# A change to a kernel

A Trainium2 kernel in raw Bass. Each change is traced through the code before it is run; then its result is given, and at the end why.

## The inputs

From the reference program:

~~~python
kernel_name = 'mk_hybrid_d1_jaxref_r4_1fb269'
~~~

The reference program's inputs, by name, type and shape:

~~~text
L0_attn_a_x: float32 [2, 2048, 256]
L0_attn_a_WQ: float32 [256, 256]
L0_attn_a_bQ: float32 [256]
L0_attn_a_WK: float32 [256, 256]
L0_attn_a_bK: float32 [256]
L0_attn_a_WV: float32 [256, 256]
L0_attn_a_bV: float32 [256]
L0_attn_a_WO: float32 [256, 256]
L0_attn_a_bO: float32 [256]
L0_attn_a_WQr: float32 [16, 16]
L0_attn_a_WKr: float32 [16, 16]
L0_attn_b_A_log: float32 [256, 16]
L0_attn_b_D_param: float32 [256]
L0_attn_b_W_bc: float32 [256, 32]
L0_attn_b_W_dt: float32 [256, 64]
L0_attn_b_W_dtproj: float32 [64, 256]
L0_attn_b_b_dtproj: float32 [256]
L0_ffn_router_w: float32 [64, 256]
L0_ffn_w_gate: float32 [64, 256, 192]
L0_ffn_w_up: float32 [64, 256, 192]
L0_ffn_w_down: float32 [64, 192, 256]
L0_ffn_ws_gate_up: float32 [256, 384]
L0_ffn_ws_down: float32 [192, 256]
~~~

## The kernel

This version passes the check below. Parts that the changes do not touch are left out, as marked.

~~~python
from contextlib import ExitStack
import numpy as np
import concourse.bass as bass
from concourse import mybir
F32 = mybir.dt.float32
BF16 = mybir.dt.bfloat16
I32 = mybir.dt.int32
U32 = mybir.dt.uint32
ALU = mybir.AluOpType
ACT = mybir.ActivationFunctionType
AX = mybir.AxisListType
P = 128
BATCH, SEQ, D = 2, 2048, 256
TOK = BATCH * SEQ
TILES = TOK // P
DC = D // P
HEADS, DK = 16, 16
GT = 4
GROUP = GT * P
GROUPS = TOK // GROUP
# ... lines 21 to 23 left out
BANK = 512
EXPERTS, TOP, CAP, FF = 64, 8, 128, 192
FC, FP = 2, 96
ROW = D + EXPERTS
NEG = -3.0e38
SPARE = TOK
# ... lines 30 to 34 left out
class Mem:
# ... lines 36 to 39 left out
    def sb(self, name, shape, dt=F32):
        return self.ctx.enter_context(self.nc.sbuf_tensor(f"{self.tag}_{name}", shape, dt))
    def ps(self, name, shape, dt=F32):
        return self.ctx.enter_context(self.nc.psum_tensor(f"{self.tag}_{name}", shape, dt))
    def sem(self, name):
        self.sems.append(self.nc.alloc_semaphore(f"{self.tag}_{name}"))
        return self.sems[-1]
    def clear(self):
        if self.sems:
            self.nc.clear_and_free_semaphores(self.sems)
            self.nc.all_engine_barrier()
class Chain:
    def __init__(self, eng, sem, start=0):
        self.eng, self.sem, self.start, self.n = eng, sem, start, 0
# ... lines 54 to 56 left out
    def settle(self):
        self.eng.wait_ge(self.sem, v(self.start + self.n))
class Step:
    def __init__(self, eng, turn, a=1, b=0, held=None):
        self.eng, self.turn, self.a, self.b = eng, turn, a, b
# ... lines 62 to 75 left out
def early(n, k):
    return isinstance(n, int) and n < k
def turns(eng, body, count, ring, first, last):
    assert (last - first) % ring == 0 and first >= 1
    for n in range(first):
        body(n, n % ring, n // ring, count - 1 - n)
    with eng.Fori(0, (last - first) // ring) as i:
        at = Step(eng, i)
        for n in range(first, first + ring):
            body(at * ring + n, n % ring, at + n // ring, count - last)
    for n in range(last, count):
        body(n, n % ring, n // ring, count - 1 - n)
def tile_of(x_sb, t):
    return x_sb[:, bass.ds(t, 1), :].rearrange("p a d -> p (a d)")
def make_identity(eng, tile, done, value):
    eng.memset(tile, 0.0).then_inc(done, 1)
    eng.wait_ge(done, value + 1)
    n = tile.shape[1]
    eng.affine_select(out=tile, in_=tile, compare_op=ALU.not_equal, fill=1.0, base=0,
                      pattern=[[-1, n]], channel_multiplier=1).then_inc(done, 1)
def layer_norm_stats(dve, own, rows, stats, mom, var_ready):
    for j, x in enumerate(rows):
# ... lines 98 to 103 left out
    own(dve.tensor_tensor(mom[:, 3, :], mom[:, 1, :], mom[:, 1, :], ALU.mult))
    own(dve.tensor_scalar(mom[:, 4, :], mom[:, 0, :], 0.5, None, ALU.mult))
    own(dve.tensor_scalar(mom[:, 2, :], mom[:, 2, :], 1.0 / D, LN_EPS, ALU.mult, ALU.add))
    own.settle()
    dve.scalar_tensor_tensor(out=mom[:, 5, :], in0=mom[:, 3, :], scalar=0.25, in1=mom[:, 2, :],
# ... lines 109 to 119 stand in the diff
        bf = m.sb("bf", [P, 2, DC])
        bv = m.sb("bv", [P, D])
        stats = m.sb("stats", [P, GT, 6])
        mom = m.sb("mom", [P, 6, GT])
        mhalf = m.sb("mhalf", [P, GT])
        rstd = m.sb("rstd", [P, GT])
        xn = m.sb("xn", [P, GT, D])
        xnT = m.sb("xnT", [P, 2, DC, GROUP])
# ... lines 128 to 141 stand in the diff
        wf_done = m.sem("wf_done")
        wf_out = m.sem("wf_out")
        dve_own = m.sem("dve_own")
# ... lines 145 to 157 left out
        stored = [m.sem(f"stored{s}") for s in range(2)]
        block = ctx.enter_context(nc.Block())
        weights = {"q": io["WQ"], "k": io["WK"], "v": io["WV"]}
# ... lines 161 to 171 stand in the diff
                    sp.wait_ge(parts_ready, v(n * 4 + (j + 1)))
                    side, c2 = (q_dram, k_dram)[j // 2], j % 2
                    dst = side.rearrange("a (b r) n -> r a b n", b=BATCH)
                    sp.dma_start(dst[c2 * P:(c2 + 1) * P, :, bass.ds(b, 1), bass.ds(col, GROUP)]
                                 .rearrange("r a b n -> r a (b n)"), parts[:, s, j, :, :]).then_inc(stored[s], 16)
            turns(sp, group, GROUPS, 2, FIRST, LAST)
            for q in range(2):
                sp.wait_ge(stored[q], 16 * 4 * GROUPS // 2)
        @block.gpsimd
        def _(pool):
            make_identity(pool, ident[:, :], consts, 0)
# ... lines 183 to 189 stand in the diff
            def group(n, s, turn, ahead):
                if ahead:
                    rstd_of(n + 1)
                for j in range(4):
                    pool.wait_ge(part1_ready, v(n * 4 + (j + 1)))
                    pool.tensor_tensor(parts[:, s, j, 2, :], rest[:, j % 2, :], parts[:, s, j, 1, :],
                                       ALU.subtract).then_inc(parts_ready, 1)
            rstd_of(0)
            turns(pool, group, GROUPS, 2, FIRST, LAST)
# ... lines 199 to 219 stand in the diff
                    act.wait_ge(v_done, v(n * 2 - 2))
                act.activation(xnT[:, s, :, :], pT[:, :, :], ACT.Copy).then_inc(xnT_ready, 1)
            def group(n, s, turn, ahead):
                for j in range(4):
                    act.wait_ge(qk_done, v(n * 4 + (j + 1)))
                    if j >= 2 or not early(n, 1):
                        act.wait_ge(rest_ready, v(n * 4 + (j - 1)))
                    act.activation(full[:, j % 2, :], pQK[:, j, :], ACT.Identity,
                                   bias=bf[:, j // 2, j % 2:j % 2 + 1]).then_inc(full_ready, 1)
                    if not early(n, 2):
                        act.wait_ge(stored[s], v(turn * 64))
                    act.activation(parts[:, s, j, 0, :], pQK[:, j, :], ACT.Identity,
                                   bias=bf[:, j // 2, j % 2:j % 2 + 1]).then_inc(part0_ready, 1)
                if ahead:
# ... lines 234 to 258 stand in the diff
                if not early(n, 1):
                    dve.wait_ge(turned, v(n))
                for j in range(GT):
                    dve.tensor_scalar(xn[:, j, :], rows[j], mom[:, 4, j:j + 1], rstd[:, j:j + 1],
                                      ALU.subtract, ALU.mult).then_inc(xn_ready, 1)
            def group(n, s, turn, ahead):
                if ahead:
                    norm(n + 1)
                for j in range(4):
                    dve.wait_ge(part0_ready, v(n * 4 + (j + 1)))
                    dve.wait_ge(full_ready, v(n * 4 + (j + 1)))
                    if j >= 2 or not early(n, 1):
                        dve.wait_ge(parts_ready, v(n * 4 + (j - 1)))
                    dve.tensor_tensor(rest[:, j % 2, :], full[:, j % 2, :], parts[:, s, j, 0, :],
                                      ALU.subtract).then_inc(rest_ready, 1)
                    dve.wait_ge(rest_ready, v(n * 4 + (j + 1)))
                    dve.tensor_copy(parts[:, s, j, 1, :], rest[:, j % 2, :]).then_inc(part1_ready, 1)
                b = v(n) // QC
                for j in range(2):
                    dve.wait_ge(v_done, v(n * 2 + (j + 1)))
                    kt = (v(n) % QC) * GT + 2 * j
                    dst = v_sb[:, bass.ds(b, 1), :, bass.ds(kt, 2), :]
                    dve.tensor_tensor(dst.rearrange("p b h t d -> p (b h) t d"),
                                      pV[:, j, :].rearrange("p (t h d) -> p h t d", t=2, h=HEADS),
                                      bv[:, :].rearrange("p (h a d) -> p h a d", h=HEADS, a=1)
# ... lines 284 to 314 stand in the diff
                    pe.wait_ge(xnT_ready, v(n))
                for c in range(DC):
                    for j in range(GT):
                        t = pe.transpose(pT[:, c, j * P:(j + 1) * P], xn[:, j, c * P:(c + 1) * P], ident[:, :])
                t.then_inc(turned, 1)
            def group(n, s, turn, ahead):
                pe.wait_ge(xnT_ready, v(n + 1))
                for j in range(4):
                    side, c2 = "qk"[j // 2], j % 2
                    if not early(n, 1):
                        pe.wait_ge(part0_ready, v(n * 4 + (j - 3)))
                    for c in range(DC):
                        t = pe.matmul(pQK[:, j, :], wf[side][:, c, c2 * P:(c2 + 1) * P], xnT[:, s, c, :],
                                      start=(c == 0), stop=(c == DC - 1))
                    t.then_inc(qk_done, 1)
                if ahead:
                    turn_group(n + 1)
                for j in range(2):
                    if not early(n, 1):
                        pe.wait_ge(v_out, v(n * 2 + (j - 1)))
                    for q in range(2 * j, 2 * j + 2):
                        for c in range(DC):
                            t = pe.matmul(pV[:, j, (q % 2) * D:(q % 2 + 1) * D], xnT[:, s, c, q * P:(q + 1) * P],
# ... lines 338 to 345 stand in the diff
    HALF = 8
    GR = STEPS // HALF
    LEAD = KT
    LOADS = 2 * len(Q_PARTS)
    FIRST, LAST = 1, NH - 4
    assert (LAST - FIRST) % SLOTS == 0 and STEPS % SLOTS == 1
    with ExitStack() as ctx:
# ... lines 353 to 355 left out
        vh = [m.sb(f"vh{s}", [P, KT, DK + 1]) for s in range(SLOTS)]
# ... lines 357 to 359 left out
        nm = m.sb("nm", [P, SHIFT_ROWS, KT], BF16)
        nmT = m.sb("nmT", [SHIFT_ROWS * KT, P], BF16)
        identb = m.sb("identb", [P, P], BF16)
# ... lines 363 to 368 stand in the diff
        pO = m.ps("pO", [P, BANK])
        O = pO[:, 0:KT * (DK + 1)].rearrange("p (t c d) -> p t c d", c=QC, d=DK + 1)
        NT = pO[0:SHIFT_ROWS * KT, 384:384 + P]
        qk_in = [m.sem(f"qk_in{s}") for s in range(SLOTS)]
        shift_in = [m.sem(f"shift_in{s}") for s in range(SLOTS)]
        consts = m.sem("consts")
# ... lines 375 to 384 left out
        nm_hi = m.sem("nm_hi")
        nm_ready = m.sem("nm_ready")
        nm_turned = m.sem("nm_turned")
# ... lines 388 to 393 stand in the diff
                head(n, n % SLOTS, n // SLOTS, NH - 1 - n)
            with eng.Fori(0, (last - first) // SLOTS) as i:
                at = Step(eng, i)
# ... lines 397 to 400 left out
        def start(n):
            return isinstance(n, int) and n == 0
        @block.sync
        def _(sp):
            def load(n, s):
                for side, tile, sel in ((q_dram, qs[s], Q_PARTS), (k_dram, ks[s], K_PARTS)):
                    for r, part in enumerate(sel):
                        sp.dma_start(tile[DK * r:DK * r + DK, :],
                                     side[part, bass.ds(v(n * DK), DK), :]).then_inc(qk_in[s], 16)
# ... lines 410 to 414 left out
            def head(n, s, turn, ahead):
                if ahead >= 2:
                    if not start(n):
                        sp.wait_ge(summed, v(GR * n - 1))
# ... lines 419 to 431 stand in the diff
                pool.affine_select(out=comb[:, c, :], in_=comb[:, c, :], compare_op=ALU.not_equal, fill=1.0,
                                   base=-32 * c, pattern=[[-1, DK + 1]], channel_multiplier=1).then_inc(consts, 1)
            for s in range(SLOTS):
# ... lines 435 to 437 left out
                pool.memset(vh[s][:, :, DK:DK + 1], 1.0).then_inc(consts, 1)
            pool.wait_ge(consts, 7 + 2 * SLOTS)
            def fetch(n, s):
                src = v_sb[:, :, :, :, :].rearrange("p b h t d -> p (b h) t d")[:, bass.ds(v(n), 1), :, :]
                pool.tensor_copy(vh[s][:, :, 0:DK], src.rearrange("p n t d -> p (n t) d")).then_inc(v_in, 1)
# ... lines 443 to 451 left out
        def _(act):
# ... lines 453 to 457 left out
            def head(n, s, turn, ahead):
                for g in range(GR):
                    if not (start(n) and g < 2):
                        act.wait_ge(summed, v(GR * n + g - 1))
                    for j in range(HALF):
# ... lines 463 to 466 left out
                        act.activation(probs[:, k % (2 * HALF), :], pS[:, (s + k) % 3, :], ACT.Exp,
                                       scale=float(DK) ** -0.5).then_inc(expd, 1)
# ... lines 469 to 471 left out
        def _(dve):
# ... lines 473 to 478 left out
            def negate(n, s):
# ... lines 480 to 483 left out
                dve.tensor_scalar(nm[:, 0, :], mx[:, :], -1.0, None, ALU.mult).then_inc(nm_hi, 1)
                dve.wait_ge(nm_hi, v(n + 1))
                dve.scalar_tensor_tensor(out=nm[:, 1, :], in0=mx[:, :], scalar=-1.0, in1=nm[:, 0, :],
                                         op0=ALU.mult, op1=ALU.subtract).then_inc(nm_ready, 1)
# ... lines 488 to 492 left out
            def normalise(n):
# ... lines 494 to 498 left out
                dve.tensor_tensor(dst.rearrange("p n (c t) d -> p (n c) t d", c=QC),
                                  O[:, :, :, 0:DK].rearrange("p t c d -> p c t d"),
                                  rden[:, :, :].rearrange("p c (t a) -> p c t a", a=1).to_broadcast([P, QC, GT, DK]),
                                  ALU.mult).then_inc(normed, 1)
# ... lines 503 to 525 left out
        def _(pe):
# ... lines 527 to 544 left out
            def values(n, s, g, half):
# ... lines 546 to 551 left out
                for j in range(QC * half, QC * half + QC):
                    t, c = (HALF * g + j) // QC, j % QC
                    mm = pe.matmul(pA[32 * c:32 * c + DK + 1, :], vh[s][:, t, :],
# ... lines 555 to 608 left out
        rows = m.sb("rows", [P, 2, GT, D])
        aT = m.sb("aT", [P, 2, DC, GROUP])
        pT = m.ps("pT", [P, DC, BANK])
        pO = m.ps("pO", [P, 2, BANK])
        w_in = m.sem("w_in")
# ... lines 614 to 640 left out
            def group(n, s, turn, ahead):
                act.wait_ge(turned, v(n + 1))
                if not early(n, 2):
                    act.wait_ge(made, v(n * 2 - 2))
                act.activation(aT[:, s, :, :], pT[:, :, :], ACT.Copy).then_inc(aT_ready, 1)
                if ahead >= 2:
                    stage(n + 2, s)
# ... lines 648 to 652 left out
            def group(n, s, turn, ahead):
                for j in range(2):
                    dve.wait_ge(made, v(n * 2 + (j + 1)))
                    dve.wait_ge(biased, v(n + 1))
                    pair = x_sb[:, bass.ds(v(n * GT) + 2 * j, 2), :]
                    dve.tensor_tensor(pair, pair, pO[:, j, :].rearrange("p (t d) -> p t d", t=2), ALU.add)\
                       .then_inc(added, 1)
# ... lines 660 to 672 left out
            def group(n, s, turn, ahead):
                if ahead:
                    turn_group(n + 1, (s + 1) % 2)
                pe.wait_ge(aT_ready, v(n + 1))
                for j in range(2):
                    if not early(n, 1):
                        pe.wait_ge(added, v(n * 2 + (j - 1)))
                    for t in range(2):
                        for c in range(DC):
                            at = (2 * j + t) * P
                            mm = pe.matmul(pO[:, j, t * D:(t + 1) * D], aT[:, s, c, at:at + P], wo[:, c, :],
                                           start=(c == 0), stop=(c == DC - 1))
                    mm.then_inc(made, 1)
            turn_group(0, 0)
            turns(pe, group, GROUPS, 2, 2, GROUPS - 2)
def phase_route(nc, io, tag, x_sb, ident, table, order, xnT_all):
    G = 4
    N = TILES // G
    HT = TILES // 2
    with ExitStack() as ctx:
# ... lines 693 to 701 left out
        rows = m.sb("rows", [P, 2, G, ROW])
# ... lines 703 to 714 left out
        pT = m.ps("pT", [P, DC, BANK])
        pL = m.ps("pL", [P, 2, BANK])
        pV = m.ps("pV", [P, BANK])
        VT = pV[:, 0:2 * P]
        w_in = m.sem("w_in")
        consts = m.sem("consts")
# ... lines 721 to 733 left out
        weights = m.sem("weights")
# ... lines 735 to 740 left out
        FIRST, LAST = 2, N - 2
# ... lines 742 to 745 left out
            def group(n, s, turn, ahead):
                sp.wait_ge(weights, v(n + 1))
                for h in range(2):
                    sp.dma_start(dst[:, h, bass.ds(v(n * 2), 2), :], rows[:, s, 2 * h:2 * h + 2, :])\
                      .then_inc(stored[s], 16)
# ... lines 751 to 757 left out
            def group(n, s, turn, ahead):
                pool.wait_ge(var_ready, v(n + 1))
                pool.tensor_tensor(rstd[:, :], mom[:, 5, :], mhalf[:, :], ALU.pow).then_inc(rstd_ready, 1)
# ... lines 761 to 769 left out
            def group(n, s, turn, ahead):
                if ahead:
                    copy_xnT(n + 1)
                act.wait_ge(lg_less, v(n + 1))
                if not early(n, 1):
                    act.wait_ge(weights, v(n))
                act.activation(ex[:, :, :], less[:, :, :], ACT.Exp).then_inc(exp_ready, 1)
# ... lines 777 to 855 left out
        def _(pe):
            pe.wait_ge(w_in, 16)
            for c in range(DC):
                mm = pe.transpose(pT[:, c, 0:EXPERTS], rw[:, c * P:(c + 1) * P], ident[0:EXPERTS, 0:EXPERTS])
            mm.then_inc(rw_turned, 1)
            pe.wait_ge(rwT_ready, 1)
            def turn_group(n, s):
# ... lines 863 to 865 left out
                for c in range(DC):
                    for q in range(G):
                        mm = pe.transpose(pT[:, c, q * P:(q + 1) * P], rows[:, s, q, c * P:(c + 1) * P], ident[:, :])
                mm.then_inc(turned, 1)
            def logits_of(n, s):
# ... lines 871 to 873 left out
                for q in range(G):
                    for c in range(DC):
                        mm = pe.matmul(pL[:, s, q * EXPERTS:(q + 1) * EXPERTS], xnT[:, c, q * P:(q + 1) * P],
                                       rwT[:, c, :], start=(c == 0), stop=(c == DC - 1))
                mm.then_inc(logits, 1)
            def group(n, s, turn, ahead):
                if ahead:
                    turn_group(n + 1, (s + 1) % 2)
                    logits_of(n + 1, (s + 1) % 2)
                pe.wait_ge(val_ready, v(n + 1))
                if not early(n, 1):
                    pe.wait_ge(val_out, v(n))
                for j in range(2):
                    mm = pe.transpose(VT[:, j * P:(j + 1) * P], val[:, j, :, :].rearrange("p h e -> p (h e)"),
                                      ident[:, :])
                mm.then_inc(val_turned, 1)
# ... lines 890 to 892 left out
def phase_experts(nc, io, tag, x_sb, ident, order, xnT_all, table, sums):
    R = 6
    WR = 10
    LEAD = 4
    H, BLOCKS = FF // 3, 3
    G = 4
    N = TILES // G
    HT = TILES // 2
    with ExitStack() as ctx:
        m = Mem(nc, ctx, tag)
        firsts = m.sb("firsts", [P, CAP])
        both = m.sb("both", [EXPERTS, 2 * CAP])
# ... lines 905 to 915 left out
        wgu = m.sb("wgu", [P, WR, DC, 2 * FF])
        wd = m.sb("wd", [P, WR, 2, D])
        xg = [m.sb(f"xg{s}", [P, ROW]) for s in range(R)]
        xT = m.sb("xT", [P, 2, DC * P])
        sg = m.sb("sg", [P, 2, BLOCKS * CAP])
        hh = m.sb("hh", [P, 2, 2, CAP])
        y = [m.sb(f"y{s}", [P, D]) for s in range(R)]
        pX = m.ps("pX", [P, 2, BANK])
        pG = m.ps("pG", [P, 2, BANK])
# ... lines 925 to 939 left out
        w_in = [m.sem(f"w_in{s}") for s in range(WR)]
        consts = m.sem("consts")
        padded = m.sem("padded")
        x_in = [m.sem(f"x_in{s}") for s in range(R)]
# ... lines 944 to 946 left out
        silu_ready = m.sem("silu_ready")
        hh_ready = m.sem("hh_ready")
# ... lines 949 to 953 left out
        def _(sp):
            sp.dma_start(s_wgu[:, :, :], io["ws_gate_up"].rearrange("(c p) n -> p c n", p=P)).then_inc(s_w_in, 16)
            sp.dma_start(s_wd[:, :, :], io["ws_down"].rearrange("(c p) n -> p c n", p=FP)).then_inc(s_w_in, 16)
            sp.wait_ge(padded, 1)
            for n in range(EXPERTS):
                w = n % WR
                if n == WR:
                    sp.wait_ge(listed, 1)
                    sp.dma_start(both[:, CAP:2 * CAP], firsts[EXPERTS:P, :]).then_inc(moved, 16)
                if n >= WR:
# ... lines 964 to 972 stand in the diff
            pool.memset(hh[H:P, :, 1, :], 0.0).then_inc(padded, 1)
            pool.wait_ge(padded, 2)
            pool.iota(sloti[:, :], [[0, 1]], base=0, channel_multiplier=1).then_inc(consts, 1)
            def shared_add(n):
                for h in range(2):
                    pool.wait_ge(s_y_ready, v(n * 2 + (h + 1)))
                    rows = x_sb[:, bass.ds(v(n * 2) + HT * h, 2), :]
                    pool.tensor_tensor(rows, rows, s_y[:, h, :].rearrange("p (t d) -> p t d", t=2), ALU.add)\
                        .then_inc(s_added, 1)
            def shared(n, s, turn, ahead):
                for c in range(FC):
# ... lines 984 to 986 left out
                    pool.tensor_tensor(s_hh[:, s, c, :], s_gu[:, s, c, :], s_gu[:, s, FC + c, :], ALU.mult)\
# ... lines 988 to 990 left out
            turns(pool, shared, N, 2, 2, N - 2)
            shared_add(N - 1)
            pool.wait_ge(ids_ready, 1)
            def gather(n):
                if n >= R:
                    pool.wait_ge(y_ready, n - R + 1)
                pool.indirect_dma_start(out=xg[n % R][:, :], out_offset=None, in_=table[:, :],
                                        in_offset=bass.IndirectOffsetOnAxis(ap=ids[:, n:n + 1], axis=0))\
                    .then_inc(x_in[n % R], 16)
# ... lines 1000 to 1015 left out
        def _(act):
# ... lines 1017 to 1021 left out
            def shared(n, s, turn, ahead):
                for f in range(2 * FC):
# ... lines 1024 to 1026 left out
                    act.activation(s_gu[:, s, f, :], s_bank[f], ACT.Silu if f < FC else ACT.Copy).then_inc(s_out, 1)
                    if f % 2 and not early(n, 1):
                        shared_y(n - 1, f // 2)
            turns(act, shared, N, 2, 2, N - 2)
            for h in range(2):
                shared_y(N - 1, h)
            def copy_x(n):
# ... lines 1034 to 1036 left out
                act.activation(xT[:, n % 2, :], pX[:, n % 2, 0:DC * P], ACT.Copy).then_inc(xT_ready, 1)
            copy_x(0)
            for n in range(EXPERTS):
                if n + 1 < EXPERTS:
                    copy_x(n + 1)
                act.wait_ge(gated, n + 1)
# ... lines 1043 to 1050 stand in the diff
            def largest(out, src):
                for k in range(CAP // TOP):
                    own(dve.max(out[:, k * TOP:(k + 1) * TOP], src))
                    own.settle()
                    if k < CAP // TOP - 1:
# ... lines 1056 to 1058 left out
            dve.tensor_copy(both[:, 0:CAP], firsts[0:EXPERTS, :]).then_inc(listed, 1)
# ... lines 1060 to 1066 left out
            own(dve.tensor_scalar(found[:, :], pI[:, 0:EXPERTS], -1.0, float(TOK), ALU.mult, ALU.add))
            own(dve.tensor_scalar(empty[:, :], pI[:, 0:EXPERTS], 0.0, slotf[:, 0:1], ALU.is_equal, ALU.mult))
            own.settle()
            dve.tensor_tensor(ids[:, :], found[:, :], empty[:, :], ALU.add).then_inc(ids_ready, 1)
            def weigh(n):
                dve.wait_ge(down, n + 1)
                if n >= R:
                    dve.wait_ge(summed[n % 2], 16 * ((n - R) // 2 + 1))
                dve.tensor_scalar(y[n % R][:, :], pY[:, n % 2, 0:D], xg[n % R][:, D + n:D + n + 1], None,
                                  ALU.mult).then_inc(y_ready, 1)
            dve.wait_ge(padded, 2)
            for n in range(EXPERTS):
                q = n % 2
                dve.wait_ge(silu_ready, 2 * n + 1)
# ... lines 1081 to 1089 stand in the diff
            weigh(EXPERTS - 1)
        @block.tensor
        def _(pe):
            pe.wait_ge(s_w_in, 32)
            def shared_down(n, s, h):
# ... lines 1095 to 1097 left out
                for q in range(2):
                    for c in range(FC):
                        at = (2 * h + q) * P
                        mm = pe.matmul(pY[:, h, q * D:(q + 1) * D], s_hh[:, s, c, at:at + P], s_wd[:, c, :],
                                       start=(c == 0), stop=(c == FC - 1))
                mm.then_inc(s_down, 1)
            def shared(n, s, turn, ahead):
                for f in range(2 * FC):
                    if not early(n, 1):
                        pe.wait_ge(s_out, v(n * 4 + (f - 3)))
                    for c in range(DC):
                        mm = pe.matmul(s_bank[f], s_wgu[:, c, f * FP:(f + 1) * FP],
                                       xnT_all[:, c, bass.ds(v(n * GROUP), GROUP)],
                                       start=(c == 0), stop=(c == DC - 1))
                    mm.then_inc(s_gated, 1)
# ... lines 1113 to 1118 left out
            pe.transpose(pI[:, 0:EXPERTS], slots[:, :], ident[0:EXPERTS, 0:EXPERTS]).then_inc(ids_turned, 1)
            pe.wait_ge(s_out, 4 * N)
            pe.wait_ge(s_y_ready, 2 * N)
            def turn_x(n):
                pe.wait_ge(x_in[n % R], 16 * (n // R + 1))
# ... lines 1124 to 1126 left out
                for c in range(DC):
                    mm = pe.transpose(pX[:, n % 2, c * P:(c + 1) * P], cols[:, c, :], ident[:, :])
                mm.then_inc(turned, 1)
            def down_product(n):
                pe.wait_ge(hh_ready, 2 * (n + 1))
                if n >= 2:
                    pe.wait_ge(y_ready, n - 1)
                for c in range(2):
                    mm = pe.matmul(pY[:, n % 2, 0:D], hh[:, n % 2, c, :], wd[:, n % WR, c, :],
                                   start=(c == 0), stop=(c == 1))
                mm.then_inc(down, 1)
            turn_x(0)
            pe.wait_ge(padded, 2)
            for n in range(EXPERTS):
                w, q = n % WR, n % 2
                if n + 1 < EXPERTS:
                    turn_x(n + 1)
                pe.wait_ge(xT_ready, n + 1)
# ... lines 1145 to 1154 stand in the diff
                    down_product(n - 1)
            down_product(EXPERTS - 1)
def phase_merge(nc, tag, x_sb, sums, out):
    with ExitStack() as ctx:
# ... lines 1159 to 1164 left out
        FIRST, LAST = 2, GROUPS - 2
# ... lines 1166 to 1168 left out
        def _(sp):
            def load(n, s):
                if not early(n, 2):
                    sp.wait_ge(added, v((n - 1) * 2))
                for q in range(2):
                    src = sums[q][0:TOK, :].rearrange("(t p) d -> p t d", p=P)
                    sp.dma_start(part[:, s, q, :, :], group_of(src, n)).then_inc(s_in[s], 16)
            def group(n, s, turn, ahead):
                if ahead:
                    load(n + 1, (s + 1) % 2)
                sp.wait_ge(added, v(n * 2 + 2))
                dst = out.rearrange("b (t p) d -> p (b t) d", p=P)
                sp.dma_start(group_of(dst, n), group_of(x_sb, n)).then_inc(stored, 16)
            load(0, 0)
            turns(sp, group, GROUPS, 2, FIRST, LAST)
            sp.wait_ge(stored, 16 * GROUPS)
        @block.vector
        def _(dve):
            def group(n, s, turn, ahead):
                dve.wait_ge(s_in[s], v(turn * 32 + 32))
                for q in range(2):
                    if q:
                        dve.wait_ge(added, v(n * 2 + 1))
                    row = group_of(x_sb, n)
                    dve.tensor_tensor(row, row, part[:, s, q, :, :], ALU.add).then_inc(added, 1)
            turns(dve, group, GROUPS, 2, FIRST, LAST)
            dve.wait_ge(added, 2 * GROUPS)
# ... lines 1196 to 1204 left out
STATES, DT_RANK = 16, 64
BC = 2 * STATES
def phase_ssm_in(nc, io, tag, x_sb, sums, ident, xnT, delta, du, bc3, negA, dcol, sel, bc_dram):
    with ExitStack() as ctx:
# ... lines 1209 to 1212 left out
        bcol = m.sb("bcol", [P, DC])
# ... lines 1214 to 1232 left out
        pT = m.ps("pT", [P, DC, BANK])
# ... lines 1234 to 1236 left out
        w_in = m.sem("w_in")
# ... lines 1238 to 1240 left out
        consts = m.sem("consts")
# ... lines 1242 to 1264 left out
        FIRST, LAST = 2, GROUPS - 2
# ... lines 1266 to 1269 left out
        def _(sp):
            def load(n, s):
                if not early(n, 2):
                    sp.wait_ge(merged, v(n * 2 - 2))
                for q in range(2):
# ... lines 1275 to 1280 stand in the diff
                for r in range(3):
                    sp.dma_start(wbc[:, :, BC * r:BC * r + BC],
                                 io["W_bc"].rearrange("(c p) n -> p c n", p=P)).then_inc(w_in, 16)
# ... lines 1284 to 1295 stand in the diff
        def _(pool):
            pool.memset(mhalf[:, :], -0.5).then_inc(consts, 1)
            pool.memset(sel[:, :, :], 0.0).then_inc(consts, 1)
# ... lines 1299 to 1303 left out
            def merge(n, s, turn):
                pool.wait_ge(s_in[s], v(turn * 32 + 32))
                rows = x_sb[:, bass.ds(v(n * GT), GT), :]
                for q in range(2):
                    if q:
                        pool.wait_ge(merged, v(n * 2 + 1))
                    pool.tensor_tensor(rows, rows, part[:, s, q, :, :], ALU.add).then_inc(merged, 1)
            def product(n):
                pool.wait_ge(delta_ready, v(n + 1))
                pool.wait_ge(xnT_ready, v(n * 2 + 2))
                pool.tensor_tensor(cols(du, n), cols(delta, n), cols(xnT, n), ALU.mult).then_inc(du_ready, 1)
            def group(n, s, turn, ahead):
                pool.wait_ge(var_ready, v(n + 1))
                pool.tensor_tensor(rstd[:, :], mom[:, 5, :], mhalf[:, :], ALU.pow).then_inc(rstd_ready, 1)
                if ahead >= 2:
                    merge(n + 2, s, turn + 1)
                if not early(n, 1):
                    product(n - 1)
# ... lines 1322 to 1325 left out
            pool.wait_ge(du_ready, GROUPS)
            pool.wait_ge(consts, 5)
        @block.scalar
        def _(act):
            act.wait_ge(w_in, 16 * 8)
            act.activation(alog[:, :, :], alog[:, :, :], ACT.Exp).then_inc(a_ready, 1)
            def copy_xnT(n):
                act.wait_ge(turned, v(n + 1))
                act.activation(cols(xnT, n), pT[:, :, :], ACT.Copy).then_inc(xnT_ready, 2)
            def group(n, s, turn, ahead):
# ... lines 1336 to 1364 left out
            act.wait_ge(xnT_ready, 2 * GROUPS)
            act.wait_ge(hi_placed, GROUPS)
        @block.vector
        def _(dve):
            dve.wait_ge(a_ready, 1)
            dve.tensor_scalar(negA[:, :, :], alog[:, :, :], -1.0, None, ALU.mult).then_inc(a_ready, 1)
            dve.wait_ge(consts, 1)
            OWN_LN, OWN_BC, OWN_SOFT = 10, 2, 3
            def norm(n):
# ... lines 1374 to 1380 left out
                for j in range(GT):
                    dve.tensor_scalar(xn[:, j, :], tile_of(x_sb, v(n * GT) + j), mom[:, 4, j:j + 1], rstd[:, j:j + 1],
                                      ALU.subtract, ALU.mult).then_inc(xn_ready, 1)
            def group(n, s, turn, ahead):
# ... lines 1385 to 1431 left out
            def group(n, s, turn, ahead):
                pe.wait_ge(xnT_ready, v(n * 2 + 2))
                if not early(n, 1):
                    pe.wait_ge(low_ready, v(n))
                for c in range(DC):
                    mm = pe.matmul(pL[0:DT_RANK, :], wdt[:, c, :], cols(xnT, n)[:, c, :],
                                   start=(c == 0), stop=(c == DC - 1))
                mm.then_inc(projected, 1)
                if not early(n, 1):
                    pe.wait_ge(bc_ready, v(n * 2))
                for c in range(DC):
                    mm = pe.matmul(pB[0:3 * BC, :], wbc[:, c, :], cols(xnT, n)[:, c, :],
                                   start=(c == 0), stop=(c == DC - 1))
                mm.then_inc(projected, 1)
                pe.wait_ge(low_ready, v(n + 1))
                if not early(n, 1):
                    pe.wait_ge(pos_ready, v(n * 2))
                for c in range(DC):
                    mm = pe.matmul(pD[:, c, :], wdp[:, c * P:(c + 1) * P], low[:, :], start=True, stop=True)
                mm.then_inc(dt_done, 1)
                if ahead:
                    turn_group(n + 1)
            turn_group(0)
            turns(pe, group, GROUPS, 2, FIRST, LAST)
def phase_scan(nc, tag, ident, xnT, delta, du, bc3, negA, dcol, sel, bc_dram):
# ... lines 1457 to 1461 left out
    B_RING, C_RING, H_RING, HC_RING, D_RING = 4, 2, 4, 3, 4
    YLAG = 2
    with ExitStack() as ctx:
# ... lines 1465 to 1474 left out
        consts = m.sem("consts")
        b_in = [m.sem(f"b_in{s}") for s in range(B_RING)]
# ... lines 1477 to 1615 left out
        def _(pe):
# ... lines 1617 to 1622 left out
            def total(b, k):
# ... lines 1624 to 1630 left out
                for c in range(DC):
                    mm = pe.matmul(pY[:, c, :], ident[:, :], hc[hc_slot(k)][:, c, :],
                                   start=(n == 0), stop=(n == STATES - 1))
                mm.then_inc(summed, 1)
# ... lines 1635 to 1642 left out
def phase_ssm_out(nc, tag, x_sb, yT, ident):
    with ExitStack() as ctx:
# ... lines 1645 to 1660 left out
        def _(dve):
            def pair(n, s, turn, ahead):
                dve.wait_ge(turned, v(n + 1))
                rows = x_sb[:, bass.ds(v(n * 2), 2), :]
# ... lines 1665 to 1669 left out
        def _(pe):
            def pair(n, s, turn, ahead):
# ... lines 1672 to 1674 left out
                for t in range(2):
                    for c in range(DC):
                        mm = pe.transpose(pY[:, s, t * D + c * P:t * D + (c + 1) * P],
                                          y[:, s, c, t * P:(t + 1) * P], ident[:, :])
                mm.then_inc(turned, 1)
            turns(pe, pair, PAIRS, 2, 2, PAIRS - 2)
def state_space(nc, io, x_sb, sums, ident):
    with ExitStack() as ctx:
# ... lines 1683 to 1691 left out
        phase_ssm_in(nc, io, "si", x_sb, sums, ident, xnT, delta, du, bc3, negA, dcol, sel, bc_dram)
        phase_scan(nc, "sc", ident, xnT, delta, du, bc3, negA, dcol, sel, bc_dram)
        phase_ssm_out(nc, "so", x_sb, xnT, ident)
def build(nc, io, out):
    q_dram = nc.dram_tensor("query_parts", [3, BATCH * D, SEQ], BF16, kind="Internal").ap()
    k_dram = nc.dram_tensor("key_parts", [3, BATCH * D, SEQ], BF16, kind="Internal").ap()
    table = nc.dram_tensor("token_table", [TOK + P, ROW], F32, kind="Internal").ap()
    sums = [nc.dram_tensor(f"expert_sum{i}", [TOK + P, D], F32, kind="Internal").ap() for i in range(4)]
    nc.disable_value_cache = True
    with ExitStack() as ctx:
        m = Mem(nc, ctx, "all")
        ident = m.sb("ident", [P, P])
        x_sb = m.sb("x", [P, TILES, D])
        with ExitStack() as outputs:
# ... lines 1706 to 1713 stand in the diff
        ffn(nc, io, "f2", x_sb, ident, table, sums[2:4], out)
NAMES = {
    "L0_attn_a_": ("x", "WQ", "bQ", "WK", "bK", "WV", "bV", "WO", "bO", "WQr", "WKr"),
    "L0_attn_b_": ("A_log", "D_param", "W_bc", "W_dt", "W_dtproj", "b_dtproj"),
    "L0_ffn_": ("router_w", "w_gate", "w_up", "w_down", "ws_gate_up", "ws_down"),
}
def kernel(**inputs):
# ... lines 1721 to 1723 left out
    arrays, io = {}, {}
    for prefix, names in NAMES.items():
        for name in names:
            a = np.ascontiguousarray(inputs[prefix + name])
            arrays[f"in_{name}"] = a
            io[name] = nc.dram_tensor(f"in_{name}", a.shape, mybir.dt.from_np(a.dtype), kind="ExternalInput").ap()
    out = nc.dram_tensor("out_x", (BATCH, SEQ, D), F32, kind="ExternalOutput").ap()
    build(nc, io, out)
    r = run_bass_kernel_spmd(nc, [arrays], core_ids=[0])
    return r.results[0]["out_x"]
~~~

## The check

Each version is built for the chip and then run in the instruction-level simulator with its race detector on. The run must end, and the outputs must be finite and agree with the reference within bounds. A version can fail by a data race, a semaphore race, a deadlock, NaN or inf, wrong values, a read of memory that it has not written, or a refusal by the build. The simulator fills memory that was never written with NaN and refuses most reads of bytes that still belong to an earlier tile. The race detector takes semaphore waits and drains, with what follows from them, as order. Queue order serves between TensorE's matmuls and transposes, except in the row-tile case below; on another engine it does not order a compute instruction's write after an earlier compute instruction's read, whatever the distance. It also counts as data races, when nothing orders them, two engines on one PSUM bank and 32-partition quadrant, reads included; two matmuls from different row tiles of one tiling mode into one bank and quadrant; and two Pool instructions in which different Q7 cores both read or both write the same 16 partitions, the cores being counted from each operand's start partition. A wait on an engine's compute instruction covers its earlier compute instructions. Most reads of SBUF or PSUM bytes last written under another tensor's name are refused, padding included.

## Change 1, to the kernel above

~~~diff
--- before.py
+++ after.py
@@ -109,11 +109,11 @@
                              op0=ALU.mult, op1=ALU.add).then_inc(var_ready, 1)
 def row_bcast(v, n):
     return v.rearrange("(a n) -> a n", a=1).to_broadcast([P, n])
-def phase_qkv(nc, io, x_sb, v_sb, ident, q_dram, k_dram, sums, table):
+def phase_qkv(nc, io, x_sb, v_sb, ident, q_dram, k_dram):
     with ExitStack() as ctx:
         m = Mem(nc, ctx, "qkv")
         w_sb = {s: m.sb(f"w{s}", [P, DC, D]) for s in "qkv"}
-        wT = m.sb("wT", [P, DC, D])
+        wT = {s: m.sb(f"wT{s}", [P, DC, D]) for s in "qk"}
         wr = {s: m.sb(f"wr{s}", [P, P]) for s in "qk"}
         wf = {s: m.sb(f"wf{s}", [P, DC, D]) for s in "qk"}
         bcol = {s: m.sb(f"bcol{s}", [P, DC]) for s in "qk"}
@@ -128,14 +128,13 @@
         full = m.sb("full", [P, 2, GROUP])
         rest = m.sb("rest", [P, 2, GROUP])
         parts = m.sb("parts", [P, 2, 4, 3, GROUP], BF16)
-        zeros = m.sb("zeros", [P, ROW])
         pT = m.ps("pT", [P, DC, BANK])
         pQK = m.ps("pQK", [P, 4, BANK])
         pV = m.ps("pV", [P, 2, BANK])
-        w_in = m.sem("w_in")
-        x_in = m.sem("x_in")
+        w_in = {s: m.sem(f"w_in{s}") for s in "qkv"}
+        b_in = m.sem("b_in")
+        x_in = [m.sem(f"x_in{n}") for n in range(4)]
         consts = m.sem("consts")
-        cleared = m.sem("cleared")
         blocks = m.sem("blocks")
         wt_done = m.sem("wt_done")
         wt_out = m.sem("wt_out")
@@ -161,11 +160,17 @@
         biases = {"q": io["bQ"], "k": io["bK"]}
         ranks = {"q": io["WQr"], "k": io["WKr"]}
         FIRST, LAST = 2, GROUPS - 2
+        def rank_blocks(eng, s):
+            for h in range(P // DK):
+                eng.dma_start(wr[s][DK * h:DK * h + DK, DK * h:DK * h + DK], ranks[s]).then_inc(blocks, 16)
         @block.sync
         def _(sp):
             xs = io["x"].rearrange("b (t p) d -> p (b t) d", p=P)
             for n in range(4):
-                sp.dma_start(x_sb[:, 8 * n:8 * n + 8, :], xs[:, 8 * n:8 * n + 8, :]).then_inc(x_in, 16)
+                sp.dma_start(x_sb[:, 8 * n:8 * n + 8, :], xs[:, 8 * n:8 * n + 8, :]).then_inc(x_in[n], 16)
+                if n == 0:
+                    sp.wait_ge(consts, 5)
+                    rank_blocks(sp, "k")
             def group(n, s, turn, ahead):
                 b, col = v(n) // QC, (v(n) % QC) * GROUP
                 for j in range(4):
@@ -183,7 +188,6 @@
             pool.memset(mhalf[:, :], -0.5).then_inc(consts, 1)
             pool.memset(wr["q"][:, :], 0.0).then_inc(consts, 1)
             pool.memset(wr["k"][:, :], 0.0).then_inc(consts, 1)
-            pool.memset(zeros[:, :], 0.0).then_inc(consts, 1)
             def rstd_of(n):
                 pool.wait_ge(var_ready, v(n + 1))
                 pool.tensor_tensor(rstd[:, :], mom[:, 5, :], mhalf[:, :], ALU.pow).then_inc(rstd_ready, 1)
@@ -199,21 +203,14 @@
         @block.scalar
         def _(act):
             for s in "qkv":
-                act.dma_start(w_sb[s][:, :, :], weights[s].rearrange("(c p) n -> p c n", p=P)).then_inc(w_in, 16)
-            act.dma_start(bv[:, :], row_bcast(io["bV"], D)).then_inc(w_in, 16)
+                act.dma_start(w_sb[s][:, :, :], weights[s].rearrange("(c p) n -> p c n", p=P)).then_inc(w_in[s], 16)
+                if s == "k":
+                    act.wait_ge(consts, 5)
+                    rank_blocks(act, "q")
             with nc.allow_non_contiguous_dma(reason="two bias columns"):
                 for s in "qk":
-                    act.dma_start(bcol[s][:, :], biases[s].rearrange("(c p) -> p c", p=P)).then_inc(w_in, 16)
-            act.wait_ge(consts, 5)
-            for s in "qk":
-                for h in range(P // DK):
-                    act.dma_start(wr[s][DK * h:DK * h + DK, DK * h:DK * h + DK], ranks[s]).then_inc(blocks, 16)
-            act.wait_ge(consts, 6)
-            for to in sums:
-                act.dma_start(to.rearrange("(t p) c -> p t c", p=P),
-                              zeros[:, 0:D].rearrange("p (a c) -> p a c", a=1).to_broadcast([P, TILES + 1, D]))\
-                   .then_inc(cleared, 16)
-            act.dma_start(table[SPARE:SPARE + P, :], zeros[:, :]).then_inc(cleared, 16)
+                    act.dma_start(bcol[s][:, :], biases[s].rearrange("(c p) -> p c", p=P)).then_inc(b_in, 16)
+            act.dma_start(bv[:, :], row_bcast(io["bV"], D)).then_inc(b_in, 16)
             def copy_xnT(n, s):
                 act.wait_ge(turned, v(n + 1))
                 if not early(n, 2):
@@ -234,25 +231,26 @@
                     copy_xnT(n + 1, (s + 1) % 2)
             copy_xnT(0, 0)
             turns(act, group, GROUPS, 2, FIRST, LAST)
-            act.wait_ge(cleared, 16 * (len(sums) + 1))
         @block.vector
         def _(dve):
-            for n, s in enumerate("qk"):
-                dve.wait_ge(wt_done, n + 1)
-                if n:
-                    dve.wait_ge(wf_done, n)
-                for c in range(DC):
-                    dve.tensor_copy(wT[:, c, :], pT[:, c, 0:D]).then_inc(wt_out, 1)
-                dve.wait_ge(wf_done, n + 1)
-                for c in range(DC):
-                    dve.tensor_copy(wf[s][:, c, :], pQK[:, c, 0:D]).then_inc(wf_out, 1)
-                dve.tensor_copy(bf[:, n, :], pQK[:, 2, 0:DC]).then_inc(wf_out, 1)
-            dve.wait_ge(x_in, 64)
-            dve.wait_ge(w_in, 96)
             dve.wait_ge(consts, 3)
+            def fold():
+                for n, s in enumerate("qk"):
+                    dve.wait_ge(wt_done, n + 1)
+                    dve.tensor_copy(wT[s][:, :, :], (pT, pV)[n][:, :, 0:D]).then_inc(wt_out, 1)
+                for n, s in enumerate("qk"):
+                    dve.wait_ge(wf_done, n + 1)
+                    dve.tensor_copy(wf[s][:, :, :], pQK[:, DC * n:DC * (n + 1), 0:D]).then_inc(wf_out, 1)
+                dve.wait_ge(wf_done, 3)
+                dve.tensor_copy(bf[:, :, :], pV[:, 0, 0:2 * DC].rearrange("p (n c) -> p n c", n=2)).then_inc(wf_out, 1)
             def norm(n):
                 own = Chain(dve, dve_own, n * OWN_LN)
                 rows = [tile_of(x_sb, v(n * GT) + j) for j in range(GT)]
+                if early(n, 1):
+                    dve.wait_ge(x_in[0], 16)
+                elif isinstance(n, int) and n == 2:
+                    for c in range(1, 4):
+                        dve.wait_ge(x_in[c], 16)
                 layer_norm_stats(dve, own, rows, stats, mom, var_ready)
                 assert own.n == OWN_LN
                 dve.wait_ge(rstd_ready, v(n + 1))
@@ -284,31 +282,34 @@
                                       .to_broadcast([P, HEADS, 2, DK]), ALU.add).then_inc(v_out, 1)
             OWN_LN = 10
             norm(0)
+            fold()
+            dve.wait_ge(b_in, 48)
             turns(dve, group, GROUPS, 2, FIRST, LAST)
             dve.wait_ge(v_out, 2 * GROUPS)
         @block.tensor
         def _(pe):
             pe.wait_ge(consts, 5)
-            pe.wait_ge(w_in, 96)
-            pe.wait_ge(blocks, 16 * 2 * (P // DK))
             for n, s in enumerate("qk"):
-                if n:
-                    pe.wait_ge(wt_out, 2 * n)
+                pe.wait_ge(w_in[s], 16)
                 for c2 in range(DC):
                     for c in range(DC):
-                        t = pe.transpose(pT[:, c2, c * P:(c + 1) * P], w_sb[s][:, c, c2 * P:(c2 + 1) * P], ident[:, :])
+                        t = pe.transpose((pT, pV)[n][:, c2, c * P:(c + 1) * P],
+                                         w_sb[s][:, c, c2 * P:(c2 + 1) * P], ident[:, :])
                 t.then_inc(wt_done, 1)
-                pe.wait_ge(wt_out, 2 * (n + 1))
-                if n:
-                    pe.wait_ge(wf_out, 3 * n)
+            pe.wait_ge(blocks, 16 * 2 * (P // DK))
+            pe.wait_ge(b_in, 48)
+            for n, s in enumerate("qk"):
+                pe.wait_ge(wt_out, n + 1)
                 for c in range(DC):
                     for c2 in range(DC):
-                        pe.matmul(pQK[:, c, c2 * P:(c2 + 1) * P], wT[:, c2, c * P:(c + 1) * P], wr[s][:, :],
+                        t = pe.matmul(pQK[:, DC * n + c, c2 * P:(c2 + 1) * P], wT[s][:, c2, c * P:(c + 1) * P],
+                                      wr[s][:, :], start=True, stop=True)
+                t.then_inc(wf_done, 1)
+            for n, s in enumerate("qk"):
+                for c2 in range(DC):
+                    t = pe.matmul(pV[:, 0, n * DC + c2:n * DC + c2 + 1], wr[s][:, :], bcol[s][:, c2:c2 + 1],
                                   start=True, stop=True)
-                for c2 in range(DC):
-                    t = pe.matmul(pQK[:, 2, c2:c2 + 1], wr[s][:, :], bcol[s][:, c2:c2 + 1], start=True, stop=True)
-                t.then_inc(wf_done, 1)
-            pe.wait_ge(wf_out, 6)
+            t.then_inc(wf_done, 1)
             def turn_group(n):
                 pe.wait_ge(xn_ready, v(n * GT + GT))
                 if not early(n, 1):
@@ -338,8 +339,10 @@
                                           w_sb["v"][:, c, :], start=(c == 0), stop=(c == DC - 1))
                     t.then_inc(v_done, 1)
             turn_group(0)
+            pe.wait_ge(wf_out, 3)
+            pe.wait_ge(w_in["v"], 16)
             turns(pe, group, GROUPS, 2, FIRST, LAST)
-def phase_attention(nc, v_sb, a_sb, q_dram, k_dram):
+def phase_attention(nc, v_sb, a_sb, q_dram, k_dram, sums, table):
     SLOTS = 3
     NH = BATCH * HEADS
     STEPS = QC * KT
@@ -363,6 +366,7 @@
         comb = m.sb("comb", [P, QC, DK + 1])
         acc_sb = m.sb("acc_sb", [P, GROUP])
         rden = m.sb("rden", [P, QC, GT])
+        zeros = m.sb("zeros", [P, ROW])
         pR = m.ps("pR", [P, 3, BANK])
         pS = m.ps("pS", [P, 3, BANK])
         pA = m.ps("pA", [P, BANK])
@@ -388,6 +392,8 @@
         nmT_ready = m.sem("nmT_ready")
         inverted = m.sem("inverted")
         normed = m.sem("normed")
+        zeroed = m.sem("zeroed")
+        cleared = m.sem("cleared")
         block = ctx.enter_context(nc.Block())
         def heads(eng, head, first=FIRST, last=LAST):
             for n in range(first):
@@ -419,13 +425,24 @@
                     load(n + 2, (s + 2) % SLOTS)
                 if ahead >= 1:
                     shift(n + 1, (s + 1) % SLOTS)
+            def clear(some):
+                for to in some:
+                    sp.dma_start(to.rearrange("(t p) c -> p t c", p=P),
+                                 zeros[:, 0:D].rearrange("p (a c) -> p a c", a=1).to_broadcast([P, TILES + 1, D]))\
+                      .then_inc(cleared, 16)
             load(0, 0)
             load(1, 1)
+            sp.wait_ge(zeroed, 1)
+            sp.dma_start(table[SPARE:SPARE + P, :], zeros[:, :]).then_inc(cleared, 16)
+            clear(sums[0:2])
             shift(0, 0)
             heads(sp, head)
+            clear(sums[2:4])
+            sp.wait_ge(cleared, 16 * (len(sums) + 1))
         @block.gpsimd
         def _(pool):
             make_identity(pool, identb[:, :], consts, 0)
+            pool.memset(zeros[:, :], 0.0).then_inc(zeroed, 1)
             pool.memset(comb[:, :, :], 0.0).then_inc(consts, 1)
             for c in range(QC):
                 pool.wait_ge(consts, 3 + c)
@@ -964,9 +981,8 @@
                     sp.wait_ge(down, n - WR + 1)
                 for k, name in enumerate(("w_gate", "w_up")):
                     sp.dma_start(wgu[:, w, :, k * FF:(k + 1) * FF], io[name][n].rearrange("(p c) f -> p c f", c=DC))                      .then_inc(w_in[w], 16)
-                rows = io["w_down"][n].rearrange("(p r) d -> p r d", r=BLOCKS)
-                sp.dma_start(wd[0:H, w, :, :], rows[:, 0:2, :]).then_inc(w_in[w], 16)
-                sp.dma_start(wd[H:P, w, 0, :], rows[:, 2, :]).then_inc(w_in[w], 16)
+                sp.dma_start(wd[:, w, 0, :], io["w_down"][n, 0:P, :]).then_inc(w_in[w], 16)
+                sp.dma_start(wd[0:H, w, 1, :], io["w_down"][n, P:FF, :]).then_inc(w_in[w], 16)
         @block.gpsimd
         def _(pool):
             pool.memset(wd[H:P, :, 1, :], 0.0).then_inc(padded, 1)
@@ -1043,8 +1059,7 @@
                 if n >= 2:
                     act.wait_ge(hh_ready, 2 * (n - 1))
                 act.activation(sg[H:P, n % 2, 0:2 * CAP], pG[0:H, n % 2, 0:2 * CAP], ACT.Silu).then_inc(silu_ready, 1)
-                act.activation(sg[H:P, n % 2, 2 * CAP:3 * CAP], pG[0:H, n % 2, 2 * CAP:3 * CAP],
-                               ACT.Silu).then_inc(silu_ready, 1)
+                act.activation(sg[0:H, n % 2, 2 * CAP:3 * CAP], pG[H:P, n % 2, 0:CAP], ACT.Silu).then_inc(silu_ready, 1)
         @block.vector
         def _(dve):
             own = Chain(dve, ids_own)
@@ -1081,9 +1096,9 @@
                 if n >= 2:
                     dve.wait_ge(down, n - 1)
                 dve.tensor_tensor(hh[0:H, q, :, :].rearrange("p c n -> p (c n)"), sg[H:P, q, 0:2 * CAP],
-                                  pG[H:P, q, 0:2 * CAP], ALU.mult).then_inc(hh_ready, 1)
+                                  pG[H:P, q, CAP:3 * CAP], ALU.mult).then_inc(hh_ready, 1)
                 dve.wait_ge(silu_ready, 2 * n + 2)
-                dve.tensor_tensor(hh[H:P, q, 0, :], sg[H:P, q, 2 * CAP:3 * CAP], pG[H:P, q, 2 * CAP:3 * CAP],
+                dve.tensor_tensor(hh[H:P, q, 0, :], sg[0:H, q, 2 * CAP:3 * CAP], pG[0:H, q, 2 * CAP:3 * CAP],
                                   ALU.mult).then_inc(hh_ready, 1)
                 if n >= 1:
                     weigh(n - 1)
@@ -1145,10 +1160,9 @@
                 pe.wait_ge(w_in[w], 64 * (n // WR + 1))
                 if n >= 2:
                     pe.wait_ge(hh_ready, 2 * (n - 1))
-                blocks = wgu[:, w, :, :].rearrange("p c (n r) -> p c r n", r=BLOCKS)
                 for k in range(BLOCKS):
                     for c in range(DC):
-                        mm = pe.matmul(pG[:, q, k * CAP:(k + 1) * CAP], blocks[:, c, k, :], xT[:, q, c * P:(c + 1) * P],
+                        mm = pe.matmul(pG[:, q, k * CAP:(k + 1) * CAP], wgu[:, w, c, k * P:(k + 1) * P], xT[:, q, c * P:(c + 1) * P],
                                        start=(c == 0), stop=(c == DC - 1))
                 mm.then_inc(gated, 1)
                 if n >= 1:
@@ -1275,6 +1289,7 @@
                     src = sums[q][0:TOK, :].rearrange("(t p) d -> p t d", p=P)
                     sp.dma_start(part[:, s, q, :, :], src[:, bass.ds(v(n * GT), GT), :]).then_inc(s_in[s], 16)
             load(0, 0)
+            load(1, 1)
             sp.dma_start(wdt[:, :, :], io["W_dt"].rearrange("(c p) r -> p c r", p=P)).then_inc(w_in, 16)
             sp.dma_start(wdp[:, :], io["W_dtproj"]).then_inc(w_in, 16)
             with nc.allow_non_contiguous_dma(reason="short rows of small weights"):
@@ -1284,12 +1299,14 @@
                 sp.dma_start(bcol[:, :], io["b_dtproj"].rearrange("(c p) -> p c", p=P)).then_inc(w_in, 16)
                 sp.dma_start(dcol[:, :], io["D_param"].rearrange("(c p) -> p c", p=P)).then_inc(w_in, 16)
                 sp.dma_start(alog[:, :, :], io["A_log"].rearrange("(c p) n -> p c n", p=P)).then_inc(w_in, 16)
-            def group(n, s, turn, ahead):
-                if ahead:
-                    load(n + 1, (s + 1) % 2)
+            load(2, 0)
+            def group(n, s, turn, ahead):
+                if ahead >= 3:
+                    load(n + 3, (s + 1) % 2)
                 sp.wait_ge(row_ready, v(n + 1))
                 sp.dma_start(bc_dram[:, bass.ds(v(n * GROUP), GROUP)], bc_row[:, s, :]).then_inc(row_stored[s], 16)
-            turns(sp, group, GROUPS, 2, FIRST, LAST)
+            for n in range(GROUPS):
+                group(n, n % 2, n // 2, GROUPS - 1 - n)
             for s in range(2):
                 sp.wait_ge(row_stored[s], 16 * GROUPS // 2)
         @block.gpsimd
@@ -1706,8 +1723,8 @@
             a_sb = Mem(nc, outputs, "all").sb("a", [P, BATCH, HEADS, KT, DK])
             with ExitStack() as values:
                 v_sb = Mem(nc, values, "all").sb("v", [P, BATCH, HEADS, KT, DK])
-                phase_qkv(nc, io, x_sb, v_sb, ident, q_dram, k_dram, sums, table)
-                phase_attention(nc, v_sb, a_sb, q_dram, k_dram)
+                phase_qkv(nc, io, x_sb, v_sb, ident, q_dram, k_dram)
+                phase_attention(nc, v_sb, a_sb, q_dram, k_dram, sums, table)
             phase_attention_out(nc, io, x_sb, a_sb, ident)
         ffn(nc, io, "f1", x_sb, ident, table, sums[0:2], None)
         state_space(nc, io, x_sb, sums[0:2], ident)
~~~

### Trace

1. The hunks in order.
- phase_qkv signature: drops `sums, table`. `wT` becomes two tiles, `zeros` goes, `w_in` splits three ways, `b_in` is new, `x_in` splits four ways and `cleared` goes.
- SP and ACT issue the rank blocks: "k" on SP, "q" on ACT.
- Pool drops its zeros memset.
- ACT drops the clears.
- DVE: norm(0) moves ahead of `fold()`, which copies from pT, pV and pQK.
- PE: the k transposes go to pV, the folded products to pQK banks 0-3, the bias products to pV bank 0.
- phase_attention: gains `zeros`, `zeroed`, `cleared`, with the clears on SP.
- phase_experts: `wd` loads, Silu operands, DVE products and the stationary slice of pG all change.
- phase_ssm_in: SP loads run three ahead, as a Python loop.
- build: call arguments.

2. Does `consts` still reach 5 in phase_qkv? make_identity gives 2, mhalf 3, wr q 4, wr k 5. Every remaining wait asks for 5 or 3. `blocks` gets 8 DMAs from SP and 8 from ACT, and PE waits `16 * 2 * (P // DK)` = 256, the full total, so no partial count is trusted. `b_in` has bcol q, bcol k and bv, which is 48.

3. PSUM in the fold. PE transposes q into pT and k into pV. DVE copies pT after `wt_done` 1, while PE may be writing pV, in other banks. PE n=0 waits `wt_out` 1 and writes pQK banks 0-1; n=1 waits 2 and writes banks 2-3. DVE's first wf copy, after `wf_done` 1, reads banks 0-1 only. The bias products go to pV bank 0 after `wt_out` 2, so DVE has finished with pV, and bf is copied after `wf_done` 3. No bank is shared at one time.

4. Could the reordered DVE and PE wait on each other? norm(0) needs `x_in[0]`, consts and Pool's rstd; nothing from PE. fold needs the PE transposes, which need w_in and consts. PE `turn_group(0)` waits for xn_ready 4, already given by norm(0). `wf_out` ends at 2 + 1 = 3 and PE waits 3 before its turns. ACT reads bf only after `qk_done`, which follows that wait. There is no cycle.

5. x chunks: one chunk holds 8 tiles, two groups. norm(0) waits for chunk 0, which also covers norm(1) with tiles 4-7. norm(2) comes from group(1), and with FIRST = 2 it is called with an integer, so its branch waits for chunks 1-3. Later norms follow on the same engine. bv is read after DVE's `b_in` 48, and w_v after PE's `w_in["v"]` 16.

6. Attention clears. Pool writes zeros and increments `zeroed`; SP waits 1 before any DMA that reads it. The `consts` numbering is untouched, because the memset uses another semaphore. `cleared` gets 1 + 2 + 2 = 5 DMAs, 80, and SP waits 16 * 5. Those destinations are used only in later phases. zeros adds 1280 bytes; the SBUF total cannot be formed, since lines are left out.

7. SSM loads. load(2,0) waits `merged` 2, which merge(0) gives, and load(0) was issued first. In group n, load(n+3) uses slot (n+1)%2 = (n+3)%2 and waits merged 2n+4, so merge(n+1), the slot's previous reader, is done and its `s_in` wait has been met. n=0: load(3,1) after merged 4; n=2: load(5,1) after 8; n=4: load(7,1) after 12; n=5 loads none. Loads 0-7 are each issued once. merge(n+1) needs load(n+1) and earlier var_ready, not SP's later row store. The calls of merge(0) and merge(1) lie in left-out lines.

8. Expert values. The columns of wgu are gate 0-191, then up 0-191, cut into blocks of 128. With H = 64, block 0 has gate 0-63 on the low half and gate 64-127 on the high; block 1 has gate 128-191 low and up 0-63 high; block 2 has up 64-127 low and up 128-191 high. The first Silu puts gates 0-63 and 128-191 in `sg[H:P]`, and DVE multiplies by `pG[H:P, q, CAP:3 * CAP]`, ups 0-63 and 128-191: right pairs. The second Silu takes `pG[H:P, .., 0:CAP]`, gates 64-127, to `sg[0:H]`, which meets `pG[0:H, 2CAP:3CAP]`, ups 64-127. So hh chunk 0 is features 0-127 and chunk 1 low is 128-191, matching the `wd` rows `0:P` and `P:FF`. The upper part of chunk 1 stays zeroed. Each product has one SBUF and one PSUM input, so the operands are legal. Four DMAs give the awaited 64.

9. Who touches pG bank q, and when? For n=0, q=0:
- PE finishes and increments `gated`.
- ACT, after gated 1, reads `pG[0:H, 0, 0:256]` and increments silu_ready to 1, then at once reads `pG[H:P, 0, 0:CAP]`, raising it to 2.
- DVE has `dve.wait_ge(silu_ready, 2 * n + 1)`, that is 1, then reads `pG[H:P, q, CAP:3 * CAP]`. Its wait for 2 stands only after that product.

Does anything order ACT's second read against DVE's first product? `silu_ready` 1 covers only ACT's first activation. The `down` wait applies for n >= 2 and concerns older experts. ACT waits for nothing from DVE before its second activation except `hh_ready` 2(n-1), an earlier expert. So both engines may read partitions 64-127 of one bank, quadrants 2 and 3, unordered.

10. Do the disjoint columns help? pG is [P, 2, 512] in fp32, so each q is exactly one 2 KiB bank. The Trainium skill's PSUM page states that ScalarE and VectorE on one bank and quadrant collide, reads with reads included, even at disjoint columns. The removed code had ACT's second Silu on `pG[0:H]` while DVE read `pG[H:P]`, in different quadrants; swapping the halves took that separation away. The same pattern holds at n=31 (silu_ready 63 against 64) and n=63 (127 against 128).

11. DVE's second product reads `pG[0:H]` after silu_ready 2n+2, which covers both activations, so it is ordered. PE's reuse of the bank waits for hh_ready 2(n-1), and both DVE products are covered. Only the pair of step 9 is open.

12. Weighing: the earlier phases close on the printed lines, and the expert arithmetic is right. The one fault is the unordered ACT and DVE reads of pG's upper quadrants, present for every expert regardless of timing, because the detector goes by waits. The forecast is a data race reported as a PSUM bank conflict in the first expert phase.

Verdict before the run: it fails with a data race (chance of passing: 4 in 100).

### Result

The version failed with a data race.

~~~text
PsumBankConflict: PSUM bank conflict (core 0): DVE READ(f1e_pG) and the earlier Activation READ(f1e_pG) both use PSUM bank 2, partitions 64-95, and nothing orders them: the earlier instruction is Activation instruction #2258 and engine DVE is only synchronized with Activation instructions through #2257.
Prior Instruction I-13744 : ACT Activation out=[dt.float32@f1e_sg_set+256:[[768, 64], [1, 128]]] in=[dt.float32@f1e_pG_set+65536:[[1024, 64], [1, 128]], 0, 1, 0] func=ActivationFunctionType.Silu  update:S[f1e_silu_ready]++1
Current Instruction I-14321 : DVE TensorTensor wait:S[f1e_silu_ready]>=1 out=[dt.float32@f1e_hh_set:[[512, 64], [1, 256]]] in=[dt.float32@f1e_sg_set+49152:[[768, 64], [1, 256]], dt.float32@f1e_pG_set+65664:[[1024, 64], [1, 256]]] op=AluOpType.mult  update:S[f1e_hh_ready]++1
~~~

## Trying a fix

Steps 9 and 10 found it. Activation #2258 is the second Silu, reading `pG[H:P, n % 2, 0:CAP]`; `silu_ready` 1 orders DVE only through #2257, before its `f1e_pG` read in bank 2, partitions 64-95. The first product must wait for both Silus, `2 * n + 2`.

~~~diff
--- before.py
+++ after.py
@@ -1093,5 +1093,5 @@
             for n in range(EXPERTS):
                 q = n % 2
-                dve.wait_ge(silu_ready, 2 * n + 1)
+                dve.wait_ge(silu_ready, 2 * n + 2)
                 if n >= 2:
                     dve.wait_ge(down, n - 1)
~~~

With the count at 2n+2, both ACT reads of the bank end before either DVE product starts. ACT's second Silu needs nothing from DVE's product of the same expert, so no cycle arises, and the later equal wait is merely redundant. No count or space changes. The remaining risk is a fault in the state-space phase or in later lines, which the stopped run may have hidden; the printed load order there holds, so a pass is likely. Chance of passing: 90 in 100.

The patched version passed the check.

The run confirms that the one changed count clears the reported conflict and that nothing behind it fails the check, the state-space phase included; the patched version was not run on a chip. The patch cures the fault. It gives up the overlap of the second Silu with DVE's first product, which the shared quadrants rule out anyway. The later `dve.wait_ge(silu_ready, 2 * n + 2)` could now be dropped. No part of the change is undone.

## Why change 1 failed

The rule is in the Trainium skill's PSUM page: two engines in one bank and 32-partition quadrant collide, reads against reads and disjoint columns included. Before the change the wait for `2 * n + 1` was enough, because the second Silu read `pG[0:H]`, in other quadrants than DVE's `pG[H:P]`. By that page, reads that overlap in time on a chip raise error 1004 and mostly return wrong data; this version was not run on a chip.

The trace in hindsight. The forecast was right. Step 9 decided it, by placing the wait for 1 before a product that shares partitions 64 to 127 with the second Silu; step 10 supplied the bank and quadrant rule. The pass of the patched version settles, for the simulator, the calls of merge(0) and merge(1) that step 7 left to unseen lines, and the feature pairing of step 8. Step 2 says too much: the wait for 1 on `consts` inside `make_identity` also remains. It is met by the memset before it, so the step's conclusion stands.

To carry over. When an edit moves a PSUM read to other partitions, check again every other engine's access to that bank and its 32-partition quadrants, reads included, and whether each wait count covers the moved instruction.
